# Rotary grouped-head cross-attention, residual and ternary-weight feed-forward over 64 batches

A Trainium2 kernel in raw Bass, and a series of changes to it. Each change is traced through the code, then its result is given.

The kernel first projects the context to rotated keys and values that go to DRAM scratch. It then runs 128 pairs of 128-row tiles through seven pipeline stages, from `PROJ` to `RSTD`, so that step `i` works on pair `i` for the projection, pair `i - 1` for the scores and so on to pair `i - 6`. The PE does transposes and matmuls in eight PSUM banks, scalar copies banks out and takes the exponential, pool does the rotation, head sums and powers, and the vector engine does statistics, the softmax maximum and the residual add. These four engines run the same `steps` sequence: eight unrolled steps, a loop over groups of eight, and six tail steps in which the early stages are absent. Counting semaphores order everything across engines, and a second part then quantises the residual rows and applies the feed-forward layer.

## The inputs

The reference program's inputs, by name, type and shape:

~~~text
x: float32 [64, 512, 512]
ctx_1024: float32 [64, 77, 512]
L0_xattn_Wq: float32 [512, 16, 32]
L0_xattn_Wk: float32 [512, 4, 32]
L0_xattn_Wv: float32 [512, 4, 32]
L0_xattn_Wo: float32 [32, 512]
L0_ffn_weight: float32 [512, 512]
L0_ffn_bias: float32 [512]
~~~

## The kernel

This version passes the check below. Parts that the changes do not touch are left out, as marked.

~~~python
from contextlib import ExitStack
import numpy as np
import concourse.bass as bass
from concourse import mybir
B, S, E = 64, 512, 512
CTX = 77
HEADS, GROUPS, D = 4, 4, 32
HD = HEADS * D
P = 128
EC = E // P
TPB = S // P
NP_ = B * TPB // 2
NT = B * TPB
SC = HEADS * CTX
VC = D + 2
CHUNKS = 3
CR = -(-SC // CHUNKS)
STARTS = [c * CR if (c + 1) * CR <= SC else SC - CR for c in range(CHUNKS)]
CROWS = B * CTX
CT = CROWS // P
CLAST = CROWS - CT * P
XS = 4
UN = 2 * XS
SLOTS = 16
KEPT = SLOTS
RING = SLOTS // XS
ZEROED = 5
BR = 9
CHEAD = 14
CTAIL = (CT - 6) // 4 * 4
GRP = NP_ // UN
PROJ, SCORE, VALUE, HEAD, RESID, STAT, RSTD = range(7)
EPS = 1e-5
MAGIC = float(12582912 + 0x6600)
HALF_OFFSET = 1536.0
ROPE_BASE = 10000.0
def segments():
    out = []
    for c, start in enumerate(STARTS):
        for h in range(HEADS):
            lo, hi = max(c * CR, CTX * h), min(start + CR, CTX * (h + 1))
            if lo < hi:
                out.append((c, lo - start, hi - lo, h, lo - CTX * h))
    return out
def build(nc, x, ctx_in, wq, wk, wv, wo, fw, fb, ident_d, qcos_d, qsin_d, kcos_d, ksin_d, out):
    F32, F32R = mybir.dt.float32, mybir.dt.float32r
    F16, BF16 = mybir.dt.float16, mybir.dt.bfloat16
    ALU, ACT, AX = mybir.AluOpType, mybir.ActivationFunctionType, mybir.AxisListType
    SEGS = segments()
    K_DMAS, V_DMAS = HEADS, len(SEGS)
# ... lines 51 to 54 left out
    with stack:
        def sb(name, shape, dt=F32):
            return stack.enter_context(nc.sbuf_tensor(name, shape, dt))
        def pb(name):
            return stack.enter_context(nc.psum_tensor(name, [P, 512], F32))
        def sem(name):
            return stack.enter_context(nc.semaphore(name))
        k_scr = nc.dram_tensor("k_scr", (P, 2, CROWS), F32, kind="Internal").ap()
        v_scr = nc.dram_tensor("v_scr", (CROWS, HEADS, VC), F32, kind="Internal").ap()
# ... lines 64 to 110 left out
        def early(*shape):
            n = int(np.prod(shape))
            v = x1_sb[:, at[0]:at[0] + n]
            at[0] += n
            names = "abcd"[:len(shape)]
            return v.rearrange(f"p ({' '.join(names)}) -> p {' '.join(names)}",
                               **{k: s for k, s in zip(names, shape)})
# ... lines 118 to 188 left out
        def at_least(eng, s, n):
            if isinstance(n, int) and n <= 0:
                return
            eng.wait_ge(s, n)
        def steps(eng, step):
            for k in range(UN):
                step(k, k, 0)
            with eng.Fori(1, GRP) as g:
                for k in range(UN):
                    step(g * UN + k, k, g)
            for k in range(RSTD):
                step(NP_ + k, k, GRP)
        def stage(i, k, g, lag):
            if isinstance(i, int) and not 0 <= i - lag < NP_:
                return None
            return i - lag, (k - lag) % UN, g + (k - lag) // UN
        def x1_at(kj, gj, t=None):
            off = (gj % RING) * (UN * 2 * E) + kj * 2 * E
            if t is None:
                return x1_sb[:, bass.ds(off, 2 * E)]
            return x1_sb[:, bass.ds(off + t * E, E)]
        def x1_turn(g, k):
            return ((g + (B - KEPT) // XS) % RING) * (XS * TPB * E) + k * TPB * E
        def stat_of(a, j, t, back):
            return a[:, bass.ds((j - SLOTS if back else j + B - KEPT) * TPB + t, 1)]
        block = stack.enter_context(nc.Block())
        @block.sync
        def _(sp):
# ... lines 217 to 227 left out
            def ctx_load(j, n, rows=P):
                sp.wait_ge(cT_done, j + 1)
                sp.dma_start(ctx_sb[0:rows, n, :], ctx_rows[bass.ds((j + 4) * P, rows), :]).then_inc(c_in[n], 16)
            def kv_store(j, n):
                sp.wait_ge(klo_ready, j - 1)
                sp.wait_ge(v_copied, j + 1)
                sp.wait_ge(v_ready, j + 1)
                sp.dma_start(v_scr[bass.ds(j * P, P), :, :], v_sb[:, n % 2, :, :]).then_inc(v_out[n % 2], 16)
                sp.dma_start(k_scr[:, :, bass.ds((j - 2) * P, P)], kT_sb[:, n % 2, :, :])\
                  .then_inc(k_out[n % 2], 16)
# ... lines 238 to 282 left out
            def batch_step(b, k, g, load=True, store=True):
                at_least(sp, added_t, 4 * (b - XS) + 4)
                if load:
                    sp.dma_start(x_sb[:, k, :, :].rearrange("p t e -> p (t e)"),
                                 xv[bass.ds(b, 1)].rearrange("b p t e -> p (b t e)")).then_inc(x_in[k], 16)
                if store:
                    store_x1(b - XS, k, g - 1)
            def store_x1(b, k, g):
                sp.dma_start(ov[bass.ds(b, 1)].rearrange("b p t e -> p (b t e)"),
                             x1_sb[:, bass.ds((g % RING) * (XS * TPB * E) + k * TPB * E, TPB * E)])\
                  .then_inc(x1_out[k], 16)
            def kv_step(b, k):
                at_least(sp, sc_done_t, 4 * (b - 2) + 4)
                for h in range(HEADS):
                    sp.dma_start(k_blk[D * h:D * h + D, k % 2, :, CTX * h:CTX * h + CTX],
                                 k_scr[D * h:D * h + D, :, bass.ds(b * CTX, CTX)]).then_inc(k_in[k % 2], 16)
                at_least(sp, pv_done, 2 * (b - 2) + 2)
                for c, r, n, h, a in SEGS:
                    sp.dma_start(v_blk[r:r + n, k % 2, c, h, :], v_scr[bass.ds(b * CTX + a, n), h, :])\
                      .then_inc(v_in[k % 2], 16)
# ... lines 303 to 314 left out
            def result_out(g, k, b):
                sp.wait_ge(sum_done_t, (g * XS + k) * TPB + TPB)
                sp.dma_start(ov[bass.ds(b, 1)].rearrange("b p t e -> p (b t e)"),
                             x1_sb[:, bass.ds(x1_turn(g, k), TPB * E)]).then_inc(y_out[k], 16)
            def x1_back(g, k):
                sp.wait_ge(y_out[k], (g - RING) * 16 + 16)
                sp.dma_start(x1_sb[:, bass.ds(x1_turn(g, k), TPB * E)],
                             ov[bass.ds(g * XS + k - SLOTS, 1)].rearrange("b p t e -> p (b t e)"))\
                  .then_inc(x1_in[k], 16)
            for k in range(XS):
                sp.wait_ge(x1_out[k], 16 * RING + 16 * ((B - KEPT) // XS))
            LAG = 2
# ... lines 327 to 344 left out
        def _(pool):
            pool.memset(ones_sb[:, :], 1.0).then_inc(zeroed, 1)
            pool.memset(v_sb[:, :, :, D + 1:D + 2], 1.0).then_inc(zeroed, 1)
            pool.memset(k_blk[:, :, :, :], 0.0).then_inc(zeroed, 1)
            pool.memset(v_blk[:, :, :, :, :], 0.0).then_inc(zeroed, 1)
            pool.memset(mhalf[:, :], -0.5).then_inc(zeroed, 1)
            pool.wait_ge(zeroed, ZEROED)
            def swapped(ap):
                return ap.rearrange("p (a b) -> p a b", b=2)[:, :, ::-1]
            def ctx_step(j, n):
                pool.wait_ge(k_mul, 2 * j + 2)
                at_least(pool, kT_done, j - 1)
                pool.tensor_tensor(kr_sb[:, n, :].rearrange("p (a b) -> p a b", b=2),
                                   ka_sb[:, n, :].rearrange("p (a b) -> p a b", b=2),
                                   swapped(kb_sb[:, n, :]), ALU.add).then_inc(kr_ready, 1)
            ctx_step(0, 0)
            ctx_step(1, 1)
            with pool.Fori(1, (CT + 1) // 2) as g:
                for n in range(2):
                    ctx_step(g * 2 + n, n)
            if (CT + 1) % 2:
                ctx_step(CT, 0)
            pool.wait_ge(qtable_in, 32)
            def step(i, k, g):
                proj, score, value, head, resid, stat, rstd = (stage(i, k, g, lag) for lag in range(RSTD + 1))
                if rstd:
                    j, kj, gj = rstd
                    pool.wait_ge(var_ready, j + 1)
                    pool.tensor_tensor(rs2[:, bass.ds(2 * j, 2)], ve2_sb[:, kj % 2, :], mhalf[:, :], ALU.pow)\
                        .then_inc(rs2_ready, 1)
                if head:
                    j, kj, gj = head
                    pool.wait_ge(rinv_ready, j + 1)
                    pool.tensor_tensor(pw_sb[:, :, :, :].rearrange("p t h d -> p (t h) d"),
                                       pv_sb[:, :, :, 0:D + 1].rearrange("p t h d -> p (t h) d"),
                                       rinv_sb[:, :, :].rearrange("p t h -> p (t h)").unsqueeze(2)
                                       .broadcast_to([P, 2 * HEADS, D + 1]), ALU.mult).then_inc(o_part, 1)
                if head:
                    j, kj, gj = head
                    pool.wait_ge(o_part, 2 * j + 1)
                    pool.tensor_tensor(pw2_sb[:, :, :, :], pw_sb[:, :, 0:2, :], pw_sb[:, :, 2:4, :],
                                       ALU.add).then_inc(o_part, 1)
                if score:
                    j, kj, gj = score
                    pool.wait_ge(stats_ready, 2 * j + 2)
                    pool.tensor_tensor(rs_sb[:, kj, :], ve_sb[:, kj % 4, :], mhalf[:, :], ALU.pow)\
                        .then_inc(rs_ready, 1)
                if head:
                    j, kj, gj = head
                    pool.wait_ge(o_part, 2 * j + 2)
                    pool.tensor_tensor(o_sb[:, :, :], pw2_sb[:, :, 0, :], pw2_sb[:, :, 1, :],
                                       ALU.add).then_inc(o_ready, 1)
                    at_least(pool, oT_done, j)
                    pool.tensor_tensor(ost_sb[:, :, :, 0, :],
                                       pw2_sb[:, :, 0, 0:D].unsqueeze(2).broadcast_to([P, 2, 2, D]),
                                       pw2_sb[:, :, 1, 0:D].unsqueeze(2).broadcast_to([P, 2, 2, D]),
                                       ALU.add).then_inc(o_ready, 1)
                    pool.wait_ge(o_ready, 2 * j + 2)
                    pool.tensor_tensor(ost_sb[:, :, :, 1, :],
                                       o_sb[:, :, 0:D].unsqueeze(2).broadcast_to([P, 2, 2, D]),
                                       ost_sb[:, :, :, 0, :].bitcast(F32), ALU.subtract).then_inc(ost_ready, 1)
                    pool.tensor_tensor(mean1[:, bass.ds(2 * j, 2)], o_sb[:, :, D], negm[:, kj, :],
                                       ALU.subtract).then_inc(mean_ready, 1)
                if proj:
                    j, kj, gj = proj
                    at_least(pool, qT_done, j)
                    pool.wait_ge(q_copied, j + 1)
                    half = slice(2 * (kj % 2), 2 * (kj % 2) + 2)
                    for table, dst in ((qcos, qa_sb), (qsin, qb_sb)):
                        pool.tensor_tensor(dst[:, :].rearrange("p (t h d) -> p t h d", t=2, h=HEADS),
                                           q_sb[:, :].rearrange("p (t h d) -> p t h d", t=2, h=HEADS),
                                           table[:, half, :].unsqueeze(2).broadcast_to([P, 2, HEADS, D]),
                                           ALU.mult).then_inc(rope_mul, 1)
                    pool.wait_ge(rope_mul, 2 * j + 2)
                    pool.tensor_tensor(qa_sb[:, :].rearrange("p (a b) -> p a b", b=2),
                                       qa_sb[:, :].rearrange("p (a b) -> p a b", b=2),
                                       swapped(qb_sb[:, :]), ALU.add).then_inc(qr_ready, 1)
            steps(pool, step)
        @block.scalar
        def _(act):
            def ctx_step(j, m, rows=P):
                act.wait_ge(cT_done, j + 1)
                at_least(act, kv_done, j - 1)
                act.activation(cT_sb[:, m, :, 0:rows], bank[m][:, :].rearrange("p (c r) -> p c r", c=EC)[:, :, 0:rows],
                               ACT.Copy).then_inc(cT_copied, 1)
            def ctx_late(j, m, g, rows=P):
                act.wait_ge(kv_done, j + 1)
                at_least(act, kv_read, j - 1)
                act.activation(ks_sb[0:rows, m, :], bank[2 + m][0:rows, 0:HD], ACT.Copy).then_inc(k_copied, 1)
                at_least(act, v_out[m], 16 * g)
                act.activation(v_sb[0:rows, m, :, 0:D],
                               bank[2 + m][0:rows, HD:2 * HD].rearrange("p (h d) -> p h d", h=HEADS),
                               ACT.Copy).then_inc(v_copied, 1)
            def keys_out(j, m, g, rows=P):
                act.wait_ge(kT_done, j + 1)
                at_least(act, k_out[m], 16 * g)
                act.activation(kT_r[:, m, 0, 0:rows], bank[4 + m][:, 0:rows], ACT.Copy).then_inc(kT_copied, 1)
# ... lines 442 to 464 left out
            def step(i, k, g):
                proj, score, value, head, resid, stat, rstd = (stage(i, k, g, lag) for lag in range(RSTD + 1))
                if head:
                    j, kj, gj = head
                    act.wait_ge(pv_done, j + 1)
                    at_least(act, o_part, 2 * j)
                    act.activation(pv_sb[:, :, :, :].rearrange("p t h d -> p (t h d)"),
                                   bank[6][:, 0:2 * HEADS * VC], ACT.Copy).then_inc(pv_copied, 1)
                if proj:
                    j, kj, gj = proj
                    for t in range(2):
                        act.wait_ge(xT_done_t, 2 * j + t + 1)
                        if t == 0:
                            at_least(act, q_done, j)
                        act.activation(xT_sb[:, t, :, :].rearrange("p c r -> p (c r)"), bank[t][:, :],
                                       ACT.Copy).then_inc(xT_copied_t, 1)
                if score:
                    j, kj, gj = score
                    act.wait_ge(qT_done, j + 1)
                    if resid:
                        act.wait_ge(oT_done, resid[0] + 1)
                    at_least(act, sc_done_t, 2 * j)
                    act.activation(qT_sb[:, 0, :], bank[3][:, 0:2 * P], ACT.Copy).then_inc(qT_copied, 1)
                if resid:
                    j, kj, gj = resid
                    act.wait_ge(oT_done, j + 1)
                    at_least(act, y_done_t, 2 * j)
                    act.activation(oT_sb[:, :, :].rearrange("p t r -> p (t r)"), bank[3][:, 2 * P:4 * P],
                                   ACT.Copy).then_inc(oT_copied, 1)
                if value:
                    j, kj, gj = value
                    act.wait_ge(rs_ready, j + 1)
                    for t in range(2):
                        act.wait_ge(sub_done_t, 2 * j + t + 1)
                        act.activation(e_sb[:, kj % 2, t, :], e_sb[:, kj % 2, t, :], ACT.Exp,
                                       scale=rs_sb[:, kj, t:t + 1]).then_inc(exp_done_t, 1)
                if proj:
                    j, kj, gj = proj
                    act.wait_ge(q_done, j + 1)
                    at_least(act, rope_mul, 2 * j)
                    act.activation(q_sb[:, :], bank[2][:, 0:2 * HD], ACT.Copy).then_inc(q_copied, 1)
                if value:
                    j, kj, gj = value
                    for t in range(2):
                        act.wait_ge(pT_done_t, 2 * j + t + 1)
                        if t == 0:
                            at_least(act, pv_done, j)
                        act.activation(pT_sb[0:CR, t, :], bank[6 + t][0:CR, 0:CHUNKS * P],
                                       ACT.Copy).then_inc(pT_copied_t, 1)
                if stat:
                    j, kj, gj = stat
                    act.wait_ge(added_t, 2 * j + 2)
                    for t in range(2):
                        at_least(act, sq_done, 2 * j + t)
                        act.activation(sq_sb[:, :], x1_at(kj, gj, t), ACT.Square,
                                       accum_out=ssq[:, bass.ds(2 * j + t, 1)]).then_inc(sq_done, 1)
            steps(act, step)
            act.wait_ge(scale_ready, 1)
            act.wait_ge(mean_ready, NP_)
            def quantise(g, k, back):
                j = g * XS + k
                if back:
                    act.wait_ge(x1_in[k], (g - RING) * 16 + 16)
                at_least(act, qT2_done, 2 * j - 1)
                for t in range(2):
                    act.activation(qm_sb[:, 0, t, :], x1_sb[:, bass.ds(x1_turn(g, k) + t * E, E)], ACT.Copy,
                                   bias=MAGIC, scale=stat_of(rs2, j, t, back)).then_inc(quant_01, 1)
            def scale_out(g, k, back):
                j = g * XS + k
                for t in range(TPB):
                    act.wait_ge(ffn_done_t, 4 * j + t + 1)
                    at_least(act, sum_done_t, 4 * j + t - 3)
                    act.activation(u_sb[:, t, :], bank[4 + t][:, :], ACT.Identity,
                                   bias=stat_of(mean1, j, t, back), scale=cols[:, 6:7]).then_inc(scaled_t, 1)
# ... lines 539 to 551 left out
        def _(dve):
            done = [0]
            def then(ins):
                done[0] += 1
                ins.then_inc(prep, 1)
                dve.wait_ge(prep, done[0])
# ... lines 558 to 560 left out
            dve.wait_ge(ident_in, 16)
            dve.tensor_scalar(wo_t[0:D, 0:D], ident[0:D, 0:D], wo_m[0:D, 0:1], None, ALU.mult).then_inc(wo_ready, 1)
            then(dve.tensor_scalar(woc[:, :], wo4[:, :], 1.0 / HEADS, wo_m[:, 0:1], ALU.mult, ALU.subtract))
            then(dve.tensor_copy(wst[:, :], woc[:, :]))
# ... lines 565 to 569 left out
            def ctx_step(j, n, g, rows=P):
                dve.wait_ge(k_copied, j + 1)
                at_least(dve, kr_ready, j - 1)
                for table, dst in ((kcos, ka_sb), (ksin, kb_sb)):
                    row = table[0:rows, bass.ds(j, 1), :]
                    dve.tensor_tensor(dst[0:rows, n, :].rearrange("p (h d) -> p h d", h=HEADS),
                                      ks_sb[0:rows, n, :].rearrange("p (h d) -> p h d", h=HEADS),
                                      row.broadcast_to([rows, HEADS, D]), ALU.mult).then_inc(k_mul, 1)
                dve.wait_ge(v_copied, j + 1)
                dve.tensor_tensor(vw_sb[0:rows, n, :, :], v_sb[0:rows, n, :, 0:D],
                                  wbar[0:rows, :].unsqueeze(1).broadcast_to([rows, HEADS, D]),
                                  ALU.mult).then_inc(kv_read, 1)
                dve.wait_ge(kv_read, j + 1)
                at_least(dve, v_out[n], 16 * g)
                dve.tensor_reduce(v_sb[0:rows, n, :, D:D + 1].rearrange("p h a -> p (h a)"),
                                  vw_sb[0:rows, n, :, :], AX.X, ALU.add).then_inc(v_ready, 1)
            def low_keys(j, n, rows=P):
                dve.wait_ge(kT_copied, j + 1)
                dve.tensor_tensor(kT_r[:, n, 1, 0:rows], bank[4 + n][:, 0:rows], kT_sb[:, n, 0, 0:rows],
                                  ALU.subtract).then_inc(klo_ready, 1)
            wq_groups = [wq_sb[:, :, :, g, :].rearrange("p c h d -> p (c h) d") for g in range(GROUPS)]
            wq_sum = wqs[:, :, :].rearrange("p c (h d) -> p (c h) d", h=HEADS)
            for j in range(CHEAD):
# ... lines 593 to 600 left out
                elif j == 7:
                    dve.tensor_tensor(wq_sum, wq_sum, wq_groups[3], ALU.add).then_inc(wq_summed, 1)
                elif j == 8:
                    dve.wait_ge(fw_in, 16)
                    dve.tensor_reduce(cols[:, 0:1], fw_sb.rearrange("p c k -> p (c k)"), AX.X, ALU.add,
                                      apply_absolute_value=True).then_inc(fsum_ready, 1)
                elif j == 9:
                    then(dve.tensor_reduce(rcol[:, 0:3], ident[0:BR, 0:BR].rearrange("p (a b) -> p a b", a=3),
                                           AX.X, ALU.add))
                    then(dve.tensor_reduce(rcol[:, 3:6], ident[0:BR, 0:BR].rearrange("p (a b) -> p b a", a=3),
                                           AX.X, ALU.add))
                    dve.wait_ge(fb_in, 16 * BR)
                    then(dve.tensor_copy(bpart16, fbias))
                elif j == 10:
                    then(dve.tensor_scalar(brow[:, :], bpart16, rcol[:, 3:4], None, ALU.mult))
                    then(dve.tensor_tensor(fbias, fbias, bpart16, ALU.subtract))
                elif j == 11:
                    then(dve.tensor_copy(bpart16, fbias))
                    then(dve.scalar_tensor_tensor(out=brow[:, :], in0=bpart16, scalar=rcol[:, 4:5], in1=brow[:, :],
                                                  op0=ALU.mult, op1=ALU.add))
                elif j == 12:
                    then(dve.tensor_tensor(fbias, fbias, bpart16, ALU.subtract))
                    then(dve.scalar_tensor_tensor(out=brow[:, :], in0=fbias, scalar=rcol[:, 5:6], in1=brow[:, :],
                                                  op0=ALU.mult, op1=ALU.add))
            with dve.Fori(CHEAD // 2, CTAIL // 2) as g:
                for n in range(2):
                    ctx_step(g * 2 + n, n, g)
                    low_keys(g * 2 + n - 2, n)
            for j in range(CTAIL, CT + 3):
                if j <= CT:
                    ctx_step(j, j % 2, j // 2, P if j < CT else CLAST)
                low_keys(j - 2, j % 2, P if j - 2 < CT else CLAST)
                o = j - CTAIL
                if o == 0:
                    dve.wait_ge(fsum_done, 2)
                    dve.wait_ge(wq_mean, 1)
                    then(dve.tensor_scalar(wq_m[:, :], bank[6][:, 0:HD], 1.0 / E, None, ALU.mult))
                    dve.tensor_tensor(wqs[:, :, :], wqs[:, :, :], wq_m[:, :].unsqueeze(1).broadcast_to([P, EC, HD]),
                                      ALU.subtract).then_inc(wq_centred, 1)
                    then(dve.tensor_scalar(cols[:, 1:2], bank[6][:, HD:HD + 1], 1.0 / (E * E), None, ALU.mult))
                    then(dve.tensor_scalar(cols[:, 2:3], cols[:, 1:2], 0.5, None, ALU.mult))
                    then(dve.tensor_scalar(cols[:, 3:4], cols[:, 1:2], -0.5, None, ALU.mult))
                    then(dve.tensor_copy(ident16[:, :], ident[:, :]))
                if o < EC:
                    then(dve.tensor_scalar(fpos[:, o, :], fw_sb[:, o, :], cols[:, 2:3], None, ALU.is_gt))
                    then(dve.tensor_scalar(fneg[:, o, :], fw_sb[:, o, :], cols[:, 3:4], None, ALU.is_lt))
                    dve.tensor_tensor(w16[:, o, :], fpos[:, o, :], fneg[:, o, :], ALU.subtract).then_inc(f_tern, 1)
            def step(i, k, g):
                proj, score, value, head, resid, stat, rstd = (stage(i, k, g, lag) for lag in range(RSTD + 1))
                if rstd:
                    j, kj, gj = rstd
                    if not resid:
                        dve.wait_ge(rs2_ready, j - 1)
                    dve.wait_ge(sq_done, 2 * j + 2)
                    dve.tensor_scalar(ve2_sb[:, kj % 2, :], ssq[:, bass.ds(2 * j, 2)], 1.0 / E, EPS, ALU.mult, ALU.add)\
                       .then_inc(var_ready, 1)
                if proj:
                    j, kj, gj = proj
                    dve.wait_ge(x_in[kj // 2], gj * 16 + 16)
                    dve.bn_stats(bn_sb[:, 0, :], x_sb[:, kj // 2, 2 * (kj % 2), :]).then_inc(bn_step, 1)
                if head:
                    j, kj, gj = head
                    dve.wait_ge(pv_copied, j + 1)
                    dve.reciprocal(rinv_sb[:, :, :], pv_sb[:, :, :, D + 1]).then_inc(rinv_ready, 1)
                if proj:
                    j, kj, gj = proj
                    dve.bn_stats(bn_sb[:, 1, :], x_sb[:, kj // 2, 2 * (kj % 2) + 1, :]).then_inc(bn_step, 1)
                    dve.wait_ge(bn_step, 2 * j + 2)
                if stat:
                    j, kj, gj = stat
                    dve.wait_ge(added_t, 2 * j + 2)
                    dve.tensor_reduce(amax[:, bass.ds(2 * j, 2)],
                                      x1_at(kj, gj).rearrange("p (t e) -> p t e", t=2), AX.X, ALU.max,
                                      apply_absolute_value=True).then_inc(amax_done, 1)
                if proj:
                    j, kj, gj = proj
                    for t in range(2):
                        dve.bn_aggr(mv_sb[:, t, :], bn_sb[:, t, :]).then_inc(mv_ready, 1)
                if score:
                    j, kj, gj = score
                    if resid:
                        dve.wait_ge(oT_copied, resid[0] + 1)
                    else:
                        dve.wait_ge(qT_copied, j + 1)
                    dve.tensor_tensor(qT_sb[:, 1, :], bank[3][:, 0:2 * P], qT_sb[:, 0, :].bitcast(F32),
                                      ALU.subtract).then_inc(qlo_ready, 1)
                if proj:
                    j, kj, gj = proj
                    dve.wait_ge(mv_ready, 2 * j + 2)
                    dve.tensor_scalar(ve_sb[:, kj % 4, :], mv_sb[:, :, 1], float(D), D * EPS, ALU.mult, ALU.add)\
                       .then_inc(stats_ready, 1)
                    dve.tensor_scalar(negm[:, kj, :], mv_sb[:, :, 0], -1.0, None, ALU.mult)\
                       .then_inc(stats_ready, 1)
                if resid:
                    j, kj, gj = resid
                    if kj % 2 == 0:
                        dve.wait_ge(x1_out[kj // 2], gj * 16 + 16)
                    dve.wait_ge(y_done_t, 2 * j + 2)
                    for t in range(2):
                        dve.scalar_tensor_tensor(out=x1_at(kj, gj, t), in0=x_sb[:, kj // 2, 2 * (kj % 2) + t, :],
                                                 scalar=negm[:, kj, t:t + 1], in1=bank[t][:, :],
                                                 op0=ALU.add, op1=ALU.add).then_inc(added_t, 1)
                if score:
                    j, kj, gj = score
                    at_least(dve, pT_done_t, 2 * (j - 2) + 2)
                    dve.wait_ge(sc_done_t, 2 * j + 2)
                    for t in range(2):
                        dve.tensor_reduce(mx_sb[:, t, :], bank[4 + t][:, 0:SC].rearrange("p (h a) -> p h a", h=HEADS),
                                          AX.X, ALU.max).then_inc(mx_ready, 1)
                    for t in range(2):
                        dve.wait_ge(mx_ready, 2 * j + t + 1)
                        dve.tensor_tensor(e_sb[:, kj % 2, t, :].rearrange("p (h a) -> p h a", h=HEADS),
                                          bank[4 + t][:, 0:SC].rearrange("p (h a) -> p h a", h=HEADS),
                                          mx_sb[:, t, :].unsqueeze(2).broadcast_to([P, HEADS, CTX]),
                                          ALU.subtract).then_inc(sub_done_t, 1)
            steps(dve, step)
            done[0] = 0
            def mids(ins):
                done[0] += 1
                ins.then_inc(mid, 1)
                dve.wait_ge(mid, done[0])
            dve.wait_ge(amax_done, NP_)
            dve.wait_ge(rs2_ready, NP_)
            mids(dve.tensor_tensor(st_a, amax[:, :], rs2[:, :], ALU.mult))
            dve.tensor_reduce(cols[:, 2:3], st_a, AX.X, ALU.max).then_inc(scale_T, 1)
            dve.wait_ge(scale_row, 1)
            dve.tensor_reduce(row_sb[0:1, 0:1], bank[0][0:1, 0:P], AX.X, ALU.max).then_inc(scale_B, 1)
            dve.wait_ge(scale_row, 2)
            mids(dve.tensor_scalar(cols[:, 4:5], bank[1][:, 0:1], 1.0 / 127.0, None, ALU.mult))
            dve.tensor_tensor(cols[:, 6:7], cols[:, 1:2], cols[:, 4:5], ALU.mult).then_inc(mid, 1)
            done[0] += 1
            mids(dve.reciprocal(cols[:, 5:6], cols[:, 4:5]))
            dve.tensor_scalar(cols[:, 6:7], cols[:, 6:7], 1e-30, None, ALU.max).then_inc(mid, 1)
            done[0] += 1
            dve.tensor_scalar(rs2[:, :], rs2[:, :], cols[:, 5:6], None, ALU.mult).then_inc(scale_ready, 1)
            dve.wait_ge(mid, done[0])
            a, a1, a2, part, row = (cols[0:BR, 3:4], rcol[:, 6:7], rcol[:, 7:8], a16[:, :], rcol[:, 3:4])
            mids(dve.reciprocal(a, cols[0:BR, 6:7]))
            mids(dve.tensor_copy(part, a))
            mids(dve.tensor_tensor(a1, a, part, ALU.subtract))
            mids(dve.tensor_scalar(row, part, rcol[:, 0:1], None, ALU.mult))
            mids(dve.tensor_copy(part, a1))
            mids(dve.tensor_tensor(a2, a1, part, ALU.subtract))
            mids(dve.scalar_tensor_tensor(out=row, in0=part, scalar=rcol[:, 1:2], in1=row,
                                          op0=ALU.mult, op1=ALU.add))
            mids(dve.scalar_tensor_tensor(out=row, in0=a2, scalar=rcol[:, 2:3], in1=row,
                                          op0=ALU.mult, op1=ALU.add))
            dve.tensor_scalar(bones[:, :], ones_sb[0:BR, :], row, None, ALU.mult).then_inc(bias_ready, 1)
            def unoffset(j, m):
                dve.wait_ge(qT2_done, 2 * j + m + 1)
                at_least(dve, ffn_done_t, 4 * j + 2 * m - 2)
                dve.tensor_scalar(q16T_sb[:, 2 * m:2 * m + 2, :, :],
                                  bank[m][:, :].bitcast(F16).rearrange("p (t c r) -> p t c r", t=2, c=EC),
                                  -HALF_OFFSET, None, ALU.add).then_inc(qT2_copied, 1)
            def add(g, k, t):
                dve.wait_ge(scaled_t, (g * XS + k) * TPB + t + 1)
                x1_tile = x1_sb[:, bass.ds(x1_turn(g, k) + t * E, E)]
                dve.tensor_tensor(x1_tile, x1_tile, u_sb[:, t, :], ALU.add).then_inc(sum_done_t, 1)
            def quantise(g, k, back):
                j = g * XS + k
                if back:
                    dve.wait_ge(x1_in[k], (g - RING) * 16 + 16)
                at_least(dve, qT2_done, 2 * j)
                for t in range(2):
                    dve.tensor_scalar(qm_sb[:, 1, t, :], x1_sb[:, bass.ds(x1_turn(g, k) + (2 + t) * E, E)],
                                      stat_of(rs2, j, 2 + t, back), MAGIC, ALU.mult, ALU.add).then_inc(quant_23, 1)
            def turn(g, k, back):
                j = g * XS + k
                left = B - j if isinstance(j, int) else B
                for m in range(2):
                    if left > 1:
                        unoffset(j + 1, m)
                    if m == 1 and left > 2:
                        quantise(g + (k + 2) // XS, (k + 2) % XS, back)
                    for t in range(2):
                        add(g, k, 2 * m + t)
# ... lines 777 to 788 left out
        def _(pe):
            pe.wait_ge(ident_in, 16)
            def ctx_T(j, n, g, rows=P):
                pe.wait_ge(c_in[n], g * 16 + 16)
                at_least(pe, cT_copied, j - 1)
                for c in range(EC):
                    last = pe.transpose(bank[n % 2][:, c * P:c * P + rows],
                                        ctx_sb[0:rows, n, c * P:(c + 1) * P], ident[0:rows, 0:rows])
                last.then_inc(cT_done, 1)
            def ctx_kv(j, n, rows=P):
                m = n % 2
                pe.wait_ge(cT_copied, j + 1)
                at_least(pe, v_copied, j - 1)
                for c in range(EC):
                    last = pe.matmul(bank[2 + m][0:rows, 0:2 * HD], cT_sb[:, m, c, 0:rows],
                                     wkv[:, c, :, :].rearrange("p a n -> p (a n)"), start=c == 0, stop=c == EC - 1)
                last.then_inc(kv_done, 1)
            def ctx_kT(j, n, rows=P):
                m = n % 2
                pe.wait_ge(kr_ready, j + 1)
                at_least(pe, klo_ready, j - 1)
                pe.transpose(bank[4 + m][:, 0:rows], kr_sb[0:rows, m, :], ident[0:rows, 0:rows])\
                  .then_inc(kT_done, 1)
# ... lines 812 to 835 left out
            for j in range(CTAIL, CT + 3):
                if j + 1 <= CT:
                    ctx_T(j + 1, (j + 1) % 4, (j + 1) // 4, P if j + 1 < CT else CLAST)
                if j <= CT:
                    ctx_kv(j, j % 4, P if j < CT else CLAST)
                if j - 2 < CT:
                    ctx_kT(j - 2, j % 4)
# ... lines 843 to 853 left out
            def step(i, k, g):
                proj, score, value, head, resid, stat, rstd = (stage(i, k, g, lag) for lag in range(RSTD + 1))
                if proj:
                    j, kj, gj = proj
                    if kj % 2 == 0:
                        pe.wait_ge(x_in[kj // 2], gj * 16 + 16)
                    for t in range(2):
                        at_least(pe, added_t, 2 * (j - 5) + t + 1)
                        if isinstance(j, int) and j < 5:
                            at_least(pe, xT_copied_t, 2 * (j - 1) + t + 1)
                        for c in range(EC):
                            last = pe.transpose(bank[t][:, c * P:(c + 1) * P],
                                                x_sb[:, kj // 2, 2 * (kj % 2) + t, c * P:(c + 1) * P], ident[:, :])
                        last.then_inc(xT_done_t, 1)
                    if isinstance(j, int) and j == 0:
                        ctx_kT(CT, CT % 4, CLAST)
                if score:
                    j, kj, gj = score
                    pe.wait_ge(qr_ready, j + 1)
                    for t in range(2):
                        last = pe.transpose(bank[3][:, t * P:(t + 1) * P], qa_sb[:, t * HD:(t + 1) * HD],
                                            ident[:, :])
                    last.then_inc(qT_done, 1)
                if resid:
                    j, kj, gj = resid
                    pe.wait_ge(ost_ready, j + 1)
                    for t in range(2):
                        last = pe.transpose(bank[3][:, (2 + t) * P:(3 + t) * P],
                                            ost_sb[:, t, :, :, :].rearrange("p a b d -> p (a b d)").bitcast(F32),
                                            ident[:, :])
                    last.then_inc(oT_done, 1)
                if proj:
                    j, kj, gj = proj
                    for t in range(2):
                        pe.wait_ge(xT_copied_t, 2 * j + t + 1)
                        for c in range(EC):
                            last = pe.matmul(bank[2][:, t * HD:(t + 1) * HD], xT_sb[:, t, c, :], wqs[:, c, :],
                                             start=c == 0, stop=c == EC - 1)
                    last.then_inc(q_done, 1)
                if resid:
                    j, kj, gj = resid
                    pe.wait_ge(oT_copied, j + 1)
                    if not proj:
                        pe.wait_ge(xT_copied_t, NT)
                        pe.wait_ge(added_t, 2 * j)
                    for t in range(2):
                        pe.matmul(bank[t][:, :], oT_sb[:, t, :], wst[:, :], start=True, stop=True)\
                          .then_inc(y_done_t, 1)
                if value:
                    j, kj, gj = value
                    at_least(pe, pv_copied, j)
                    pe.wait_ge(exp_done_t, 2 * j + 2)
                    for t in range(2):
                        for c, start in enumerate(STARTS):
                            last = pe.transpose(bank[6 + t][0:CR, c * P:(c + 1) * P],
                                                e_sb[:, kj % 2, t, start:start + CR], ident[:, :])
                        last.then_inc(pT_done_t, 1)
                if score:
                    j, kj, gj = score
                    slot = kj // 2 % 2
                    if kj % 2 == 0:
                        pe.wait_ge(k_in[slot], gj * (2 * K_DMAS * 16) + (kj // 4 + 1) * (K_DMAS * 16))
                    at_least(pe, sub_done_t, 2 * j)
                    pe.wait_ge(qlo_ready, j + 1)
                    for t in range(2):
                        for n, (a, b) in enumerate(((0, 1), (1, 0), (0, 0))):
                            last = pe.matmul(bank[4 + t][:, 0:SC], qT_sb[:, a, t * P:(t + 1) * P],
                                             k_blk[:, slot, b, :].bitcast(F32R), start=n == 0, stop=n == 2)
                        last.then_inc(sc_done_t, 1)
                if value:
                    j, kj, gj = value
                    slot = kj // 2 % 2
                    if kj % 2 == 0:
                        pe.wait_ge(v_in[slot], gj * (2 * V_DMAS * 16) + (kj // 4 + 1) * (V_DMAS * 16))
                    for t in range(2):
                        pe.wait_ge(pT_copied_t, 2 * j + t + 1)
                        for c in range(CHUNKS):
                            last = pe.matmul(bank[6][:, t * HEADS * VC:(t + 1) * HEADS * VC],
# ... lines 932 to 941 left out
            def q_T(j, m):
                pe.wait_ge(quant_23 if m else quant_01, 2 * j + 2)
                at_least(pe, qT2_copied, 2 * j + m - 1)
                for t in range(2):
                    for c in range(EC):
                        q16 = qm_sb[:, m, t, c * P:(c + 1) * P].bitcast(F16)
                        at0 = (t * E + c * P) // 2
                        last = pe.transpose(bank[m][:, at0:at0 + P // 2].bitcast(F16), q16[:, ::2], ident16[:, :])
                last.then_inc(qT2_done, 1)
            def ffn(j, t):
                pe.wait_ge(qT2_copied, 2 * j + t // 2 + 1)
                at_least(pe, scaled_t, 4 * j + t - 3)
                pe.matmul(bank[4 + t][:, :], bones[:, :], brow[:, :], start=True, stop=False)
                for c in range(EC):
                    last = pe.matmul(bank[4 + t][:, :], q16T_sb[:, t, c, :], wT[:, c, :], start=False,
                                     stop=c == EC - 1)
                last.then_inc(ffn_done_t, 1)
# ... lines 959 to 961 left out
            def batch(j, more=True):
                for m in range(2):
                    for t in range(2):
                        ffn(j, 2 * m + t)
                    if more:
                        q_T(j + 1, m)
# ... lines 968 to 971 left out
def kernel(**inputs):
# ... lines 973 to 977 left out
    def tables(pos):
        ang = pos.astype(f)[..., None] * inv
        c, s = np.cos(ang), np.sin(ang)
        return (np.ascontiguousarray(np.repeat(c, 2, axis=-1), f),
                np.ascontiguousarray(np.stack([s, -s], axis=-1).reshape(*pos.shape, D), f))
# ... lines 983 to 999 left out
    aps = [nc.dram_tensor(n, a.shape, mybir.dt.from_np(a.dtype), kind="ExternalInput").ap()
           for n, a in arrays.items()]
    out = nc.dram_tensor("out_y", (B, S, E), mybir.dt.float32, kind="ExternalOutput").ap()
# ... lines 1003 to 1006 left out
~~~

## The check

Each version is built for the chip and then run in the instruction-level simulator with its race detector on. The run must end, and the outputs must be finite and agree with the reference within bounds. A version can fail by a data race (a PSUM bank conflict among them), a semaphore race, a deadlock, NaN or inf, wrong values, a read of memory that it has not written, or a refusal by the build. The simulator fills memory that was never written with NaN and refuses most reads of bytes that still belong to an earlier tile.

## Change 1, to the kernel above

~~~diff
--- before.py
+++ after.py
@@ -695,8 +695,8 @@
                     j, kj, gj = resid
                     if kj % 2 == 0:
                         dve.wait_ge(x1_out[kj // 2], gj * 16 + 16)
-                    dve.wait_ge(y_done_t, 2 * j + 2)
-                    for t in range(2):
+                    for t in range(2):
+                        dve.wait_ge(y_done_t, 2 * j + t + 1)
                         dve.scalar_tensor_tensor(out=x1_at(kj, gj, t), in0=x_sb[:, kj // 2, 2 * (kj % 2) + t, :],
                                                  scalar=negm[:, kj, t:t + 1], in1=bank[t][:, :],
                                                  op0=ALU.add, op1=ALU.add).then_inc(added_t, 1)
~~~

The vector engine's residual add now waits on `y_done_t` once per half, for `2 * j + t + 1`, instead of once for both halves. Two things are to be checked: whether `bank[t]` holds its finished product when its own count is reached, and whether the PE transposes that reuse `bank[t]` wait through `added_t` for the add that reads it.

For each `t` the PE issues `pe.matmul(bank[t][:, :], oT_sb[:, t, :], wst[:, :], start=True, stop=True)`, which increments `y_done_t` once, with `t` = 0 first. Earlier pairs give 2j increments, so product `t` of pair `j` brings the count to 2j + t + 1. The Trainium skill's TensorE page states that MATMULs complete in program order, so the count means that `bank[t]` is finished. The add of half 0 can now overlap the PE's write of `bank[1]`, which is a different 2 KiB bank, so the two do not collide.

Pair `j` is projected in step `j`, and the last product in `bank[t]` before that is pair `j - 5`'s, from step `j - 1`. Add `t` of that pair raises `added_t` to 2(j - 5) + t + 1 once it has read the bank. `at_least(pe, added_t, 2 * (j - 5) + t + 1)` asks for exactly this count ahead of the transposes. For `j` below 5 no product exists yet. In the tail, `pe.wait_ge(added_t, 2 * j)` covers both adds of the pair before.

Verdict: it passes the check.

Result: the version passed the check.

## Change 2, to the kernel above

~~~diff
--- before.py
+++ after.py
@@ -367,11 +367,6 @@
             pool.wait_ge(qtable_in, 32)
             def step(i, k, g):
                 proj, score, value, head, resid, stat, rstd = (stage(i, k, g, lag) for lag in range(RSTD + 1))
-                if rstd:
-                    j, kj, gj = rstd
-                    pool.wait_ge(var_ready, j + 1)
-                    pool.tensor_tensor(rs2[:, bass.ds(2 * j, 2)], ve2_sb[:, kj % 2, :], mhalf[:, :], ALU.pow)\
-                        .then_inc(rs2_ready, 1)
                 if head:
                     j, kj, gj = head
                     pool.wait_ge(rinv_ready, j + 1)
@@ -379,6 +374,11 @@
                                        pv_sb[:, :, :, 0:D + 1].rearrange("p t h d -> p (t h) d"),
                                        rinv_sb[:, :, :].rearrange("p t h -> p (t h)").unsqueeze(2)
                                        .broadcast_to([P, 2 * HEADS, D + 1]), ALU.mult).then_inc(o_part, 1)
+                if rstd:
+                    j, kj, gj = rstd
+                    pool.wait_ge(var_ready, j + 1)
+                    pool.tensor_tensor(rs2[:, bass.ds(2 * j, 2)], ve2_sb[:, kj % 2, :], mhalf[:, :], ALU.pow)\
+                        .then_inc(rs2_ready, 1)
                 if head:
                     j, kj, gj = head
                     pool.wait_ge(o_part, 2 * j + 1)
@@ -884,6 +884,7 @@
                     last.then_inc(oT_done, 1)
                 if proj:
                     j, kj, gj = proj
+                    at_least(pe, q_copied, j)
                     for t in range(2):
                         pe.wait_ge(xT_copied_t, 2 * j + t + 1)
                         for c in range(EC):
@@ -902,8 +903,9 @@
                 if value:
                     j, kj, gj = value
                     at_least(pe, pv_copied, j)
-                    pe.wait_ge(exp_done_t, 2 * j + 2)
-                    for t in range(2):
+                    at_least(pe, pT_copied_t, 2 * j)
+                    for t in range(2):
+                        pe.wait_ge(exp_done_t, 2 * j + t + 1)
                         for c, start in enumerate(STARTS):
                             last = pe.transpose(bank[6 + t][0:CR, c * P:(c + 1) * P],
                                                 e_sb[:, kj % 2, t, start:start + CR], ident[:, :])
~~~

The pool's `rs2` power moves after the `pw_sb` product, the PE gains waits on `q_copied` and `pT_copied_t`, and its `e_sb` transposes wait on `exp_done_t` per half. Two things are to be checked: whether scalar reaches the counts in both new waits without later PE work, and whether pool reads `ve2_sb[:, kj % 2, :]` before the vector engine rewrites it.

Ahead of the projection matmuls of pair `j`, the PE's score block in the same step has waited for `qr_ready` to reach `j`. Pool makes that increment for pair `j - 1` only behind `pool.wait_ge(q_copied, j + 1)`, so `q_copied` already stands at `j`. One step earlier the PE's value matmuls waited `pe.wait_ge(pT_copied_t, 2 * j + t + 1)` for the pair before, which with `t` = 1 is the 2j now asked for. Both new waits are met on arrival. Scalar raises `exp_done_t` once per half in order, so 2j + t + 1 covers the half transposed.

The power for pair p runs in pool step p + 6, still ahead of that step's `ost_ready` for pair p + 3. The `rinv_ready` wait now ahead of the power closes no cycle, since inside the steps the vector engine waits on `rs2_ready` only in steps 132 and 133, which have no head stage. The slot is rewritten in step p + 8. In step p + 7 the vector engine's residual add waited on `y_done_t`, which lies behind `oT_copied`, `oT_done` and that `ost_ready`. Each Q7 core is strict FIFO and completion needs all eight, so the power has read by then. This chain reaches p = 124. For p = 125, `dve.wait_ge(rs2_ready, j - 1)` asks for 126, which is that power's own increment.

Verdict: it passes the check.

Result: the version passed the check.

## Change 3, to the kernel above

~~~diff
--- before.py
+++ after.py
@@ -877,6 +877,9 @@
                 if resid:
                     j, kj, gj = resid
                     pe.wait_ge(ost_ready, j + 1)
+                    if not score:
+                        pe.wait_ge(oT_copied, j)
+                        pe.wait_ge(qT_copied, NP_)
                     for t in range(2):
                         last = pe.transpose(bank[3][:, (2 + t) * P:(3 + t) * P],
                                             ost_sb[:, t, :, :, :].rearrange("p a b d -> p (a b d)").bitcast(F32),
~~~

Before the `ost_sb` transposes, in steps without a score stage, the PE now waits for `oT_copied` to reach `j` and `qT_copied` to reach `NP_`. Two things are to be checked: whether scalar can reach both counts without the `oT_done` increment that follows these waits, and whether every earlier read of `bank[3]` is finished when the transposes write it.

A resid stage without a score stage occurs only in tail steps 129, 130 and 131, where `j` is 125, 126 and 127. In the step before, the PE's products for pair `j - 1` stood behind `pe.wait_ge(oT_copied, j + 1)`, which is the count `j` asked for now. The 128th `qT_copied` is scalar's copy for pair 127 in step 128. It needs `qT_done` at 128, `oT_done` at 125 and `sc_done_t` at 254, all incremented by PE work up to the transposes of step 128. Neither count needs the `oT_done` still to come.

In the pipeline steps `bank[3]` has three readers: scalar's copy into `qT_sb[:, 0, :]`, scalar's copy into `oT_sb`, and the vector engine's subtraction into `qT_sb[:, 1, :]`. The first ends with `qT_copied` at `NP_`, which is 128. The second is finished through pair `j - 1` at `oT_copied` = `j`. The third last runs for pair 127 and raises `qlo_ready` to 128, which the PE passed in step 128 at `pe.wait_ge(qlo_ready, j + 1)`. No read of the bank is outstanding when the transposes write it.

Verdict: it passes the check.

Result: the version passed the check.

## Change 4, to the kernel above

~~~diff
--- before.py
+++ after.py
@@ -367,11 +367,6 @@
             pool.wait_ge(qtable_in, 32)
             def step(i, k, g):
                 proj, score, value, head, resid, stat, rstd = (stage(i, k, g, lag) for lag in range(RSTD + 1))
-                if rstd:
-                    j, kj, gj = rstd
-                    pool.wait_ge(var_ready, j + 1)
-                    pool.tensor_tensor(rs2[:, bass.ds(2 * j, 2)], ve2_sb[:, kj % 2, :], mhalf[:, :], ALU.pow)\
-                        .then_inc(rs2_ready, 1)
                 if head:
                     j, kj, gj = head
                     pool.wait_ge(rinv_ready, j + 1)
@@ -379,6 +374,11 @@
                                        pv_sb[:, :, :, 0:D + 1].rearrange("p t h d -> p (t h) d"),
                                        rinv_sb[:, :, :].rearrange("p t h -> p (t h)").unsqueeze(2)
                                        .broadcast_to([P, 2 * HEADS, D + 1]), ALU.mult).then_inc(o_part, 1)
+                if rstd:
+                    j, kj, gj = rstd
+                    pool.wait_ge(var_ready, j + 1)
+                    pool.tensor_tensor(rs2[:, bass.ds(2 * j, 2)], ve2_sb[:, kj % 2, :], mhalf[:, :], ALU.pow)\
+                        .then_inc(rs2_ready, 1)
                 if head:
                     j, kj, gj = head
                     pool.wait_ge(o_part, 2 * j + 1)
@@ -691,6 +691,13 @@
                        .then_inc(stats_ready, 1)
                     dve.tensor_scalar(negm[:, kj, :], mv_sb[:, :, 0], -1.0, None, ALU.mult)\
                        .then_inc(stats_ready, 1)
+                if score:
+                    j, kj, gj = score
+                    dve.wait_ge(qT_copied, j + 1)
+                    if resid:
+                        dve.wait_ge(oT_copied, resid[0] + 1)
+                    dve.tensor_tensor(qT_sb[:, 1, :], bank[3][:, 0:2 * P], qT_sb[:, 0, :].bitcast(F32),
+                                      ALU.subtract).then_inc(qlo_ready, 1)
                 if resid:
                     j, kj, gj = resid
                     if kj % 2 == 0:
~~~

The pool's `rs2` power moves after the `pw_sb` product, and the vector step gains a block writing `qT_sb[:, 1, :]` and incrementing `qlo_ready`, the existing block remaining. Two things are to be checked: whether pool reads `ve2_sb[:, kj % 2, :]` before its next write, and whether `qlo_ready` at `j + 1` means all writes of `qT_sb[:, 1, :]` for `j` are finished.

The power for pair p runs in pool step p + 6, ahead of `ost_ready` for pair p + 3 in that step. The slot is rewritten in step p + 8, and the residual add of step p + 7 waited on `y_done_t`, which lies behind that `ost_ready`. In steps 132 and 133 `dve.wait_ge(rs2_ready, j - 1)` asks for the power itself. The read is ordered before the write.

In step 1 two instructions write `qT_sb[:, 1, :]` for pair 0. The only waits between them are `dve.wait_ge(mv_ready, 2 * j + 2)`, at 4, and `dve.wait_ge(qT_copied, j + 1)`, at 1. The first count comes from `bn_aggr`, issued ahead of the first write, and the second from scalar. Neither is raised by the first write. The Trainium skill's VectorE page calls the drain between operations a start-to-start gap, not a data-visibility fence, so two unordered writes meet on the same bytes.

`qlo_ready` also rises twice per pair, so pair 0 alone satisfies the PE's wait for pair 1. That wait comes in step 2, after the double write of step 1.

Verdict: it fails with a data race.

Result: the version failed with a data race.

~~~text
RaceCondition: Single-core race (core 0)
WRITE(qT_sb) without proper synchronization with prior op WRITE(qT_sb) which is DVE instruction #244, but this WRITE is only synchronized with DVE instructions through #243.
Prior Instruction I-3695 : DVE TensorTensor wait:S[qT_copied]>=1 out=[dt.float32r@qT_sb_set+256:[[512, 128], [1, 256]]] in=[dt.float32@bank3_set:[[512, 128], [1, 256]], dt.float32@qT_sb_set:[[512, 128], [1, 256]]] op=AluOpType.subtract  update:S[qlo_ready]++1
Current Instruction I-3700 : DVE TensorTensor wait:S[qT_copied]>=1 out=[dt.float32r@qT_sb_set+256:[[512, 128], [1, 256]]] in=[dt.float32@bank3_set:[[512, 128], [1, 256]], dt.float32@qT_sb_set:[[512, 128], [1, 256]]] op=AluOpType.subtract  update:S[qlo_ready]++1
~~~
